# A change to a kernel

A Trainium2 kernel in raw Bass. Each change is traced through the code before it is run; then its result is given, and at the end why.

## The inputs

From the reference program:

~~~python
kernel_name = 'mk_perceiver_d2_seqx_r2_ca94e5'
~~~

The reference program's inputs, by name, type and shape:

~~~text
x: float32 [16, 64, 512]
ctx_1024: float32 [16, 512, 512]
mask_S2_ik0: int32 [512]
L0_xattn_qkv_w: float32 [1536, 512]
L0_xattn_proj_w: float32 [512, 512]
L0_xattn_proj_b: float32 [512]
L0_attn_Wq: float32 [512, 512]
L0_attn_bq: float32 [512]
L0_attn_Wk: float32 [512, 512]
L0_attn_bk: float32 [512]
L0_attn_Wv: float32 [512, 512]
L0_attn_bv: float32 [512]
L0_attn_Wp: float32 [32, 32]
L0_ffn_k0: bool [1024, 2048]
L0_ffn_k1: bool [2048, 2048]
L0_ffn_k2: bool [2048, 512]
L0_ffn_s0: float32 []
L0_ffn_s1: float32 []
L0_ffn_s2: float32 []
L1_xattn_Wq: float32 [512, 512]
L1_xattn_bq: float32 [512]
L1_xattn_Wk: float32 [512, 512]
L1_xattn_bk: float32 [512]
L1_xattn_Wv: float32 [512, 512]
L1_xattn_bv: float32 [512]
L1_attn_Wq: float32 [512, 1024]
L1_attn_bq: float32 [1024]
L1_attn_Wk: float32 [512, 1024]
L1_attn_bk: float32 [1024]
L1_attn_Wv: float32 [512, 1024]
L1_attn_bv: float32 [1024]
L1_attn_Wo: float32 [1024, 512]
L1_attn_bo: float32 [512]
L1_ffn_clip_x: float32 [1]
L1_ffn_clip_down: float32 [1]
L1_ffn_w_gate: float32 [1408, 512]
L1_ffn_w_up: float32 [1408, 512]
L1_ffn_w_down: float32 [512, 1408]
~~~

## The kernel

This version passes the check below. Parts that the changes do not touch are left out, as marked.

~~~python
from contextlib import ExitStack
import numpy as np
import concourse.bass as bass
from concourse import mybir
F32 = mybir.dt.float32
F32R = mybir.dt.float32r
F16 = mybir.dt.float16
BF16 = mybir.dt.bfloat16
U8 = mybir.dt.uint8
I32 = mybir.dt.int32
ALU = mybir.AluOpType
ACT = mybir.ActivationFunctionType
AX_X = mybir.AxisListType.X
P = 128
D = 512
KC = D // P
BATCH, SEQ = 16, 64
# ... lines 18 to 41 left out
class Front:
    def __init__(self, core, stack, tag):
        sb = lambda n, s, d=F32: core.sbuf(stack, f"{tag}_{n}", s, d)
# ... lines 45 to 55 left out
    def reserve_around(sb, name, slots, shape):
        sb(f"{name}_stats", [P, 24])
        slots.append(sb("k_diag2", shape))
        sb(f"{name}_columns", [P, 4 * KC * P])
class HeadWeights:
    def __init__(self, core, stack, tag, m_hi, m_lo, wqT, wk_raw, wv_raw, wk_hi, wq_hi, wk_lo, wv_lo, io, scale):
        sb = lambda n, s, d=F32: core.sbuf(stack, f"{tag}_{n}", s, d)
        sem = lambda n: core.sem(stack, f"{tag}_{n}")
        self.core, self.io, self.scale = core, io, scale
# ... lines 65 to 71 left out
        self.spread = sb("spread", [P, 4])
# ... lines 73 to 83 left out
    def load(self, sp):
        io, rows = self.io, lambda w: w.rearrange("(c p) n -> p c n", p=P)
# ... lines 86 to 89 left out
        io = self.io
# ... lines 91 to 140 left out
def cross_attention(core, block, tag, front, qw_sb, kw_sb, m_hi, m_lo, ctx_rows, ctx_cols, qw, kw, vw, out_bias, scale, mask=None, proj=None,
# ... lines 142 to 146 left out
    PT = 2 * P
    with ExitStack() as st:
        sb = lambda n, s, d=F32: core.sbuf(st, f"{tag}_{n}", s, d)
# ... lines 150 to 182 left out
        qT = sb("qT", [P, KC, PT])
# ... lines 184 to 199 left out
        bank = core.bank
        S_BANK = ET_BANK = AT_BANK = [0, 1]
        X_BANK = O_BANK = [2, 3]
# ... lines 203 to 228 left out
        s_done = sem("s_done")
# ... lines 230 to 323 left out
        def _(pe):
# ... lines 325 to 373 left out
            def turn(i, last):
                for s in range(2):
                    pe.wait_ge(ct_in[s], 32 * i + 32)
                    for k in range(KC):
                        if s == 0 and k % 2 == 0:
                            pe.wait_ge(qT_ok, 2 * i + k // 2 + 1)
                        for b in range(2):
                            tokens = slice(s * P + b * SEQ, s * P + (b + 1) * SEQ)
# ... lines 382 to 461 left out
        def _(act):
# ... lines 463 to 467 left out
            def copy_queries(n, half):
# ... lines 469 to 471 left out
                else:
                    for a in range(2):
                        c = 2 * half + a
                        ins = act.activation(qT[:, c, :], bank[Q_BANK[half]][:, a * PT:(a + 1) * PT], ACT.Identity,
                                             bias=u_col[:, c:c + 1], scale=scale)
# ... lines 477 to 489 left out
            def turn(i, last, first=False):
# ... lines 491 to 493 left out
                for s in range(2):
                    act.wait_ge(max_ok, 2 * i + s + 1)
                    scores = bank[S_BANK[s]] if proj is not None else clipped[s]
                    act.activation(e_sb[s][:, :], scores[:, :], ACT.Exp, bias=small[s][:, 0:1],
                                   accum_out=small[s][:, 1:2]).then_inc(e_ok, 1)
# ... lines 499 to 545 left out
        def _(dve):
            as_chunks = lambda ps: ps.rearrange("p (k n) -> p k n", k=KC)
            def layernorm(first, n):
# ... lines 549 to 555 left out
                for s in range(2):
                    dve.tensor_scalar(xn[s][:, :], xres[:, first + s, :], mv[:, s, 0:1], mv[:, s, 3:4],
                                      ALU.subtract, ALU.mult).then_inc(xn_ok, 1)
            def split_x(n):
                for s in range(2):
                    dve.wait_ge(xhi_ok, 2 * n + s + 1)
                    at = slice(s * P, (s + 1) * P)
# ... lines 563 to 593 left out
            if proj is None:
# ... lines 595 to 597 left out
                dve.tensor_scalar(row0[:, :], bank[7][:, KC:KC + 1], scale, None, ALU.mult).then_inc(dve_prep, 1)
# ... lines 599 to 603 left out
            def turn(i, last, first=False):
# ... lines 605 to 607 left out
                for s in range(2):
                    if proj is None:
                        dve.wait_ge(s_done, 2 * i + s + 1)
# ... lines 611 to 616 left out
                    else:
                        dve.wait_ge(s_done, 2 * i + s + 1)
                        dve.tensor_reduce(small[s][:, 0:1], bank[S_BANK[s]][:, :], AX_X, ALU.max, negate=True).then_inc(max_ok, 1)
# ... lines 620 to 626 left out
                for s in range(2):
                    dve.wait_ge(e_ok, 2 * i + s + 1)
                    dve.reciprocal(small[s][:, 2:3], small[s][:, 1:2]).then_inc(rinv_ok, 1)
                    if proj is not None:
                        dve.wait_ge(eT_done, 2 * i + s + 1)
                        dve.tensor_tensor(eT[s][:, :, :], as_chunks(bank[ET_BANK[s]][:, :]),
                                          mask_sb[:, :].rearrange("p (k o) -> p k o", o=1).to_broadcast([P, MC, P]),
                                          ALU.mult).then_inc(eT_ok, 1)
# ... lines 635 to 655 left out
                if proj is not None:
                    for s in range(2):
                        dve.wait_ge(o_ok, 2 * i + s + 1)
                        rows = o_sb[s][:, :, :, :].rearrange("p k b n -> p k (b n)")
                        dve.tensor_copy(o_hi[s][:, :, :], rows).then_inc(ohi_ok, 1)
                        dve.wait_ge(ohi_ok, 2 * i + s + 1)
                        dve.tensor_tensor(o_lo[s][:, :, :], rows, o_hi[s][:, :, :].bitcast(F32), ALU.subtract).then_inc(olo_ok, 1)
# ... lines 663 to 680 left out
        def _(pool):
            def rstd(n):
                pool.wait_ge(var_ok, 2 * n + 2)
                pool.tensor_tensor(mv[:, :, 2], mv[:, :, 1], core.eps[:, 0:1].to_broadcast([P, 2]), ALU.add).then_inc(rstd_ok, 1)
                pool.wait_ge(rstd_ok, 2 * n + 1)
                pool.tensor_tensor(mv[:, :, 3], mv[:, :, 2], core.minus_half[:, 0:1].to_broadcast([P, 2]), ALU.pow).then_inc(rstd_ok, 1)
            if biases is not None:
                pool.wait_ge(small_in, 16 * n_small)
                pool.memset(ones[:, :], 1.0).then_inc(prep, 1)
                for n, (mix, weights, by) in enumerate(((q_mix, qw_sb, bk_sb), (k_mix, kw_sb, bq_sb))):
                    for k in range(KC):
# ... lines 692 to 695 left out
                        pool.tensor_scalar(part[:, :], weights[:, k, :], by[:, k:k + 1], None, ALU.mult).then_inc(mix_ok, 1)
# ... lines 697 to 700 left out
                pool.tensor_tensor(b_mix[:, :], bq_sb[:, :], bk_sb[:, :], ALU.mult).then_inc(mix_ok, 1)
# ... lines 702 to 729 left out
class Rounding:
    def __init__(self, core, stack, io):
        nc = core.nc
        I = io["f1_wg"].shape[0]
        IC = I // P
        self.I, self.IC = I, IC
# ... lines 736 to 751 left out
        for rows, cols, kept in ((io["f1_wg"], io["f1_wgT"], self.gate), (io["f1_wu"], io["f1_wuT"], self.up)):
            parts = [{"width": half, "span": I, "at": slice(h * half, (h + 1) * half), "src": cols[k * P:(k + 1) * P, h * half:(h + 1) * half],
                      "dst": kept[:, k, h * half:(h + 1) * half]} for k in range(KC) for h in range(2)]
            self.matrices.append({"rows": [rows[c * P:(c + 1) * P, :] for c in range(IC)], "parts": parts})
        parts = [{"width": D, "span": D, "at": slice(0, D), "src": io["f1_wdT"][c * P:(c + 1) * P, :], "dst": self.down[:, c, :]} for c in range(IC)]
        self.matrices.append({"rows": [io["f1_wd"][c * P:(c + 1) * P, :] for c in range(KC)], "parts": parts})
# ... lines 758 to 766 left out
def head_attention(core, block, tag, heads, front, weights, x_done, sign_weights, sign_inputs, sign_scales):
    nc = core.nc
    xres, ident = core.xres, core.ident
    HD = D // heads
    PT = 2 * P
# ... lines 772 to 774 left out
    with ExitStack() as st:
        sb = lambda n, s, d=F32: core.sbuf(st, f"{tag}_{n}", s, d)
        sem = lambda n: core.sem(st, f"{tag}_{n}")
        bq_col, bk_col, bk_spread, out_bias, spread = weights.bq_col, weights.bk_col, weights.bk_spread, weights.out_bias, weights.spread
        wk_hi, wq_hi, wv_hi = weights.wk_hi, weights.wq_hi, weights.wv_hi
# ... lines 780 to 786 stand in the diff
        nmax = [sb(f"nmax{s}", [P, heads]) for s in range(2)]
        total = [sb(f"total{s}", [P, heads]) for s in range(2)]
# ... lines 789 to 793 left out
        scales_in, sgn, out_scale = sign_scales
        s_abs = sb("s_abs", [P, 4])
        bank = core.bank
        K_BANK = [4, 5]
        Q_BANK = [0, 1]
        S_BANK = [[0, 1], [2, 3]]
        F_BANK = [4, 5]
        V_BANK = [6, 7]
        X_BANK = [0, 1]
        PT_BANK = [4, 5]
        AV_BANK = [6, 7]
        set_ok = sem("set_ok")
        scales_loaded = sem("scales_loaded")
        stats_ok, var_ok, rstd_ok, xn_ok = front.stats_ok, front.var_ok, front.rstd_ok, front.xn_ok
# ... lines 808 to 816 left out
        s_done = sem("s_done")
# ... lines 818 to 844 left out
        def _(pe):
            def transpose_x(n):
                for s in range(2):
                    pe.wait_ge(xn_ok, 2 * (FIRST + n) + s + 1)
                    for k in range(KC):
                        mm = pe.transpose(bank[X_BANK[s]][:, k * P:(k + 1) * P], xn[s][:, k * P:(k + 1) * P], ident[:, :])
# ... lines 851 to 857 left out
            def project_transposed(banks, hi, lo, done, split=None):
                for g in range(2):
                    for a in range(2):
                        c = 2 * g + a
                        for m, (l, r) in enumerate(((hi, xT_hi), (lo, xT_hi), (hi, xT_lo))):
                            if split is not None and c == 0 and m == 2:
                                pe.wait_ge(xlo_ok, split)
                            for k in range(KC):
                                mm = pe.matmul(bank[banks[g]][:, a * PT:(a + 1) * PT], l[:, k, c * P:(c + 1) * P], r[:, k, :],
                                               start=(m == 0 and k == 0), stop=(m == 2 and k == KC - 1), skip_group_check=True)
                    mm.then_inc(done, 1)
            def project_values(s):
                for m, (l, r) in enumerate(((xT_hi, wv_hi), (xT_hi, wv_lo), (xT_lo, wv_hi))):
                    for k in range(KC):
# ... lines 872 to 884 stand in the diff
                if s == 1:
                    pe.wait_ge(pT_ok, 4 * i + n + 1)
# ... lines 887 to 889 left out
            def attend(i, s):
                pe.wait_ge(v0_ok if s == 0 else v1_ok, i + 1)
# ... lines 892 to 898 stand in the diff
                mm.then_inc(av_done, 1)
            def turn(i, first, last):
                if first:
                    pe.wait_ge(weights.lo_ok, 2 + KC)
                pe.wait_ge(xhi_ok, 2 * (FIRST + i) + 2)
                project_transposed(K_BANK, wk_hi, wk_lo, k_done, 2 * (FIRST + i) + 2)
# ... lines 905 to 921 stand in the diff
                transpose_weights(i, 0, 0)
                transpose_weights(i, 0, 1)
# ... lines 924 to 935 left out
        def _(act):
            act.preload_act_table(ACT.Exp)
            def copy_x(n):
                for s in range(2):
                    act.wait_ge(xT_done, 2 * (FIRST + n) + s + 1)
                    act.copy(xT_hi[:, :, s * P:(s + 1) * P], as_chunks(bank[X_BANK[s]][:, :])).then_inc(xhi_ok, 1)
# ... lines 942 to 957 stand in the diff
                ins.then_inc(k0_ok, 1)
                for g in range(2):
                    act.wait_ge(q_done, 2 * i + g + 1)
                    for a in range(2):
                        c = 2 * g + a
                        ins = act.activation(qT[:, c, :], bank[Q_BANK[g]][:, a * PT:(a + 1) * PT], ACT.Identity,
                                             bias=bq_col[:, c:c + 1])
# ... lines 965 to 980 left out
        def _(dve):
# ... lines 982 to 988 left out
            def normalise_x(first, n):
                dve.wait_ge(rstd_ok, 2 * (FIRST + n) + 2)
                for s in range(2):
                    dve.tensor_scalar(xn[s][:, :], xres[:, first + s, :], mv[:, s, 0:1], mv[:, s, 3:4],
                                      ALU.subtract, ALU.mult).then_inc(xn_ok, 1)
            def split_x(n):
                for s in range(2):
                    dve.wait_ge(xhi_ok, 2 * (FIRST + n) + s + 1)
                    at = slice(s * P, (s + 1) * P)
# ... lines 998 to 1004 stand in the diff
                dve.wait_ge(v_done, done)
                if first:
# ... lines 1007 to 1015 left out
            def attended(i, s):
                dve.wait_ge(e_ok, 4 * i + 2 * s + 2)
                dve.reciprocal(total[s][:, :], total[s][:, :]).then_inc(rt_ok, 1)
                dve.wait_ge(rt_ok, 2 * i + s + 1)
                dve.wait_ge(av_done, 2 * i + s + 1)
                dve.tensor_tensor(att[:, :].rearrange("p (h e) -> p h e", e=HD), bank[AV_BANK[s]][:, :].rearrange("p (h e) -> p h e", e=HD),
                                  total[s][:, :].rearrange("p (h o) -> p h o", o=1).to_broadcast([P, heads, HD]),
                                  ALU.mult).then_inc(att_ok, 1)
# ... lines 1024 to 1027 left out
            def sign_scale_steps():
                dve.wait_ge(scales_loaded, 16)
                dve.tensor_scalar(sgn[:, :], scales_in[:, 0:2], 0.0, 2.0, ALU.is_ge, ALU.mult).then_inc(sc, 1)
                dve.tensor_scalar(s_abs[:, 0:3], scales_in[:, :], -1.0, None, ALU.mult).then_inc(sc, 1)
                dve.wait_ge(sc, 2)
                dve.tensor_scalar(sgn[:, 0:1], sgn[:, 0:1], -1.0, SIGN_SHIFTS[0], ALU.add, ALU.mult).then_inc(sc, 1)
                dve.tensor_scalar(sgn[:, 1:2], sgn[:, 1:2], -1.0, SIGN_SHIFTS[1], ALU.add, ALU.mult).then_inc(sc, 1)
                dve.tensor_tensor(s_abs[:, 0:2], s_abs[:, 0:2], scales_in[:, 0:2], ALU.max).then_inc(sc, 1)
                dve.wait_ge(sc, 5)
                dve.tensor_tensor(s_abs[:, 3:4], s_abs[:, 0:1], s_abs[:, 1:2], ALU.mult).then_inc(sc, 1)
                dve.wait_ge(sc, 6)
                dve.tensor_scalar(out_scale[:, :], s_abs[:, 3:4], scales_in[:, 2:3], 4.0 * 2.0 / (SIGN_SHIFTS[0] * SIGN_SHIFTS[1]),
                                  ALU.mult, ALU.mult).then_inc(sc, 1)
                dve.wait_ge(sc, 7)
            def turn(i, first, last):
                if not last:
                    statistics(2 * i + 2, i + 1)
# ... lines 1045 to 1051 stand in the diff
                ins.then_inc(k1_ok, 1)
                _, upper, lower, expanded, _ = sign_weights
                dve.wait_ge(bits_in, 32)
                dve.tensor_tensor(expanded[:, i, :], upper[:, i, :], lower[:, i, :], ALU.subtract).then_inc(sign_ok, 1)
                negative_maxima(i, 0, 0)
                negative_maxima(i, 0, 1)
# ... lines 1058 to 1060 left out
                negative_maxima(i, 1, 0)
                if not first:
                    for s in range(2):
                        at = bass.ts(2 * i + s - 2, P)
                        dve.wait_ge(fhi_ok, 2 * i + s - 1)
                        dve.tensor_tensor(fT_lo[:, :, at], as_chunks(bank[F_BANK[s]][:, :]), fT_hi[:, :, at],
                                          ALU.subtract).then_inc(flo_ok, 1)
                negative_maxima(i, 1, 1)
# ... lines 1069 to 1096 left out
        def _(pool):
            def rstd(n):
                pool.wait_ge(var_ok, 2 * (FIRST + n) + 2)
                pool.tensor_tensor(mv[:, :, 2], mv[:, :, 1], core.eps[:, 0:1].to_broadcast([P, 2]), ALU.add).then_inc(rstd_ok, 1)
                pool.wait_ge(rstd_ok, 2 * (FIRST + n) + 1)
                pool.tensor_tensor(mv[:, :, 3], mv[:, :, 2], core.minus_half[:, 0:1].to_broadcast([P, 2]), ALU.pow).then_inc(rstd_ok, 1)
            def normalise_signs(n, again):
                pool.wait_ge(fvar_ok, 2 * n + 2)
                pool.tensor_tensor(fmv[:, :, 2], fmv[:, :, 1], core.eps[:, 0:1].to_broadcast([P, 2]), ALU.add).then_inc(frstd_ok, 1)
                pool.wait_ge(frstd_ok, 2 * n + 1)
                pool.tensor_tensor(fmv[:, :, 3], fmv[:, :, 2], core.minus_half[:, 0:1].to_broadcast([P, 2]), ALU.pow).then_inc(frstd_ok, 1)
                pool.wait_ge(frstd_ok, 2 * n + 2)
                for s in range(2):
                    if again:
                        pool.wait_ge(fT_done, 2 * n + s - 1)
                    pool.tensor_scalar(fn[s][:, :], xres[:, 2 * n + s, :], fmv[:, s, 0:1], fmv[:, s, 3:4],
                                       ALU.subtract, ALU.mult).then_inc(fn_ok, 1)
# ... lines 1114 to 1129 left out
class RotaryFront:
    def __init__(self, core, tag, heads, io, scale):
        F = io["s1_wv"].shape[1]
        FC = F // P
        NB = F // D
        AB = 2
        PT = 2 * P
        self.heads, self.F, self.FC, self.NB, self.scale, self.tag = heads, F, FC, NB, scale, tag
        with ExitStack() as early:
# ... lines 1139 to 1142 left out
            first("over_v_hi", [P, KC, F])
            self.wo_raw = first("wo_raw", [P, FC, D])
# ... lines 1145 to 1158 stand in the diff
            self.qT = sb("qT", [P, 4, AB, PT])
            self.pair = sb("pair", [P, 2, PT])
            self.v_diag = sb("v_diag", [P, 2, heads // 2, 2, F // heads])
            self.kT = sb("kT", [P, 4, AB, PT])
            self.nmax = [sb(f"nmax{s}", [P, heads]) for s in range(2)]
            self.total = [sb(f"total{s}", [P, heads]) for s in range(2)]
# ... lines 1165 to 1172 left out
            self.spread = sb("spread", [P, 4])
# ... lines 1174 to 1187 left out
        rows = lambda w: w.rearrange("(c p) n -> p c n", p=P)
# ... lines 1189 to 1194 left out
        cols = lambda t, n: t[:, :, n * D:(n + 1) * D]
# ... lines 1196 to 1220 left out
    def scale_bias(self, dve):
        dve.wait_ge(self.small_in, 16 * self.N_SMALL)
        dve.tensor_scalar(self.bq_col[:, :], self.bq_col[:, :], self.scale, None, ALU.mult).then_inc(self.scaled_ok, 1)
# ... lines 1224 to 1237 left out
class FfnFront:
    def __init__(self, core, tag, weights, clips):
        self.core, self.weights, self.clips, self.tag = core, weights, clips, tag
        I, IC = weights.I, weights.IC
        HT = TOKENS // 2
# ... lines 1243 to 1270 left out
        self.bank = [core.bank[n] for n in (2, 3, 2, 3, 6, 7, 2, 3)]
# ... lines 1272 to 1323 left out
    def normalise(self, dve, n, t):
# ... lines 1325 to 1327 left out
        dve.tensor_scalar(self.xn[t % 6][:, :], self.core.xres[:, t, :], self.mv[:, t, 0:1], self.rstd[:, t:t + 1],
                          ALU.subtract, ALU.mult).then_inc(self.xn_ok, 1)
        dve.wait_ge(self.xn_ok, t + 1)
        dve.tensor_reduce(self.a_rows[:, t:t + 1], self.xn[t % 6][:, :], AX_X, ALU.max, apply_absolute_value=True).then_inc(self.rowmax_ok, 1)
    def centre_last(self, dve):
# ... lines 1333 to 1339 left out
        dve.tensor_tensor(self.a_rows[:, t:t + 1], self.a_rows[:, t:t + 1], self.rstd[:, t:t + 1], ALU.mult).then_inc(self.rowmax_ok, 1)
# ... lines 1341 to 1345 left out
def rotary_attention(core, block, rot, front, x_done, scale, ffn, finished):
    xres, ident = core.xres, core.ident
    heads, F, NB, FC = rot.heads, rot.F, rot.NB, rot.FC
    HD = F // heads
    GROUPS = 4
    AB = FC // GROUPS
    PT = 2 * P
# ... lines 1353 to 1356 left out
    KD = len(rot.k_diag)
    with ExitStack() as st:
# ... lines 1359 to 1361 left out
        aT_hi, aT_lo, qT, kT, pair, v_diag, k_diag = rot.aT_hi, rot.aT_lo, rot.qT, rot.kT, rot.pair, rot.v_diag, rot.k_diag
        e_sb, pT, nmax, total = rot.e_sb, rot.pT, rot.nmax, rot.total
        bq_col, bk_col, bv_row, out_bias = rot.bq_col, rot.bk_col, rot.bv_row, rot.out_bias
        tables, mask_sb, ident_b, spread = rot.tables, rot.mask_sb, rot.ident_b, rot.spread
# ... lines 1366 to 1368 left out
        bank = core.bank
        S_BANK = [[0, 1], [2, 3]]
        PROJ_BANK = [6, 7, 2, 3]
        FIRST_BANK = [4, 5, 0, 1]
# ... lines 1373 to 1375 left out
        AT_BANK = [[0, 1], [4, 5]]
        X_BANK = [2, 3]
# ... lines 1378 to 1388 left out
        s_done = sem("s_done")
# ... lines 1390 to 1411 left out
        def _(sp):
            sp.wait_ge(q_done, GROUPS * TURNS)
            ffn.load(sp)
        @block.tensor
        def _(pe):
# ... lines 1417 to 1422 left out
            def project_transposed(i, first, hi, lo, done, split, groups=range(GROUPS), banks=PROJ_BANK):
                for g in groups:
                    n = first + g
                    pe.wait_ge(lo_ok, split + (1 if g < 2 else 2))
                    if n >= 4:
                        pe.wait_ge(k_read, GROUPS * i + n - 3)
                    for a in range(2):
                        c = g + GROUPS * a
                        for m, (l, r) in enumerate(((hi, xT_hi), (lo, xT_hi), (hi, xT_lo))):
                            for k in range(KC):
                                mm = pe.matmul(bank[banks[n % 4]][:, a * PT:(a + 1) * PT], l[:, k, c * P:(c + 1) * P], r[:, k, :],
                                               start=(m == 0 and k == 0), stop=(m == 2 and k == KC - 1), skip_group_check=True)
                    mm.then_inc(done, 1)
            def project_values(s, banks):
                for n in banks:
                    cols = slice(n * D, (n + 1) * D)
                    for m, (l, r) in enumerate(((xT_hi, wv_hi), (xT_hi, wv_lo), (xT_lo, wv_hi))):
                        for k in range(KC):
                            mm = pe.matmul(bank[V_BANK[s][n]][:, :], l[:, k, s * P:(s + 1) * P], r[:, k, cols],
                                           start=(m == 0 and k == 0), stop=(m == 2 and k == KC - 1))
                    mm.then_inc(v_done, 1)
            def open_scores(s):
                for n in range(NB):
                    pe.matmul(bank[S_BANK[s][n]][:, :], ident_b[:, :], mask_sb[:, :, :].rearrange("p a b -> p (a b)"),
# ... lines 1447 to 1461 stand in the diff
                    pe.wait_ge(e_ok, 4 * i + 2 * s + n + 1)
                    for j in range(4):
                        mm = pe.transpose(bank[PT_BANK[n]][:, j * P:(j + 1) * P], e_sb[n][:, j * P:(j + 1) * P], ident[:, :])
                    mm.then_inc(pT_done, 1)
            def attend(i, s):
                pe.wait_ge(att_ok, NB * (2 * i + s + 1))
                pe.wait_ge(v_ok, 2 * i + s + 1)
# ... lines 1469 to 1475 stand in the diff
                                           v_diag[:, b, m, :, :].rearrange("p a e -> p (a e)"), start=True, stop=True, skip_group_check=True)
                mm.then_inc(av_done, 1)
# ... lines 1478 to 1497 left out
            def turn(i, first, last=False):
                project_transposed(i, 0, wk_hi, wk_lo, k_done, 0, range(1, GROUPS), FIRST_BANK if first else PROJ_BANK)
                if first:
                    pe.wait_ge(*x_done)
                project_transposed(i, GROUPS, wq_hi, wq_lo, q_done, NB)
# ... lines 1503 to 1506 left out
                pe.wait_ge(q_read, GROUPS * i + 1)
                project_values(0, (0,))
# ... lines 1509 to 1519 stand in the diff
                transpose_weights(i, 0, (1,))
                attend(i, 0)
# ... lines 1522 to 1550 left out
        def _(act):
            def copy_x(n):
                for s in range(2):
                    act.wait_ge(xT_done, 2 * n + s + 1)
                    act.copy(xT_hi[:, :, s * P:(s + 1) * P], as_chunks(bank[X_BANK[s]][:, :])).then_inc(xhi_ok, 1)
            def turn(i, first, last=False):
                for m, (done, read, col, by) in enumerate(((k_done, k_read, bk_col, 1.0), (q_done, q_read, bq_col, scale))):
                    for g in range(GROUPS):
                        act.wait_ge(done, GROUPS * i + g + 1)
                        if 4 * m + g > 0:
                            act.wait_ge(prod_ok, 8 * i + 4 * m + g)
                        for a in range(2):
                            c = g + GROUPS * a
                            at = (FIRST_BANK if first and m == 0 else PROJ_BANK)[g]
                            ins = act.activation(pair[:, a, :], bank[at][:, a * PT:(a + 1) * PT], ACT.Identity,
                                                 bias=col[:, c:c + 1], scale=by)
# ... lines 1567 to 1577 left out
                    for n in range(NB):
                        act.copy(aT_hi[:, 4 * n:4 * n + 4, :], as_chunks(bank[AT_BANK[s][n]][:, :])).then_inc(aT_ok, 1)
                for s in range(2):
# ... lines 1581 to 1589 stand in the diff
                    copy_weights(s)
                if last:
                    ffn.copy(act, 0)
# ... lines 1593 to 1607 left out
        def _(dve):
            def layernorm(first, n):
# ... lines 1610 to 1616 left out
                for s in range(2):
                    dve.tensor_scalar(xn[s][:, :], xres[:, first + s, :], mv[:, s, 0:1], mv[:, s, 3:4],
                                      ALU.subtract, ALU.mult).then_inc(xn_ok, 1)
            def split_x(n):
                for s in range(2):
                    dve.wait_ge(xhi_ok, 2 * n + s + 1)
                    at = slice(s * P, (s + 1) * P)
                    dve.tensor_tensor(xT_lo[:, :, at], as_chunks(bank[X_BANK[s]][:, :]),
                                      xT_hi[:, :, at].bitcast(F32), ALU.subtract).then_inc(xlo_ok, 1)
# ... lines 1626 to 1628 left out
            def copy_values(i, s, banks=range(NB)):
                for n in banks:
                    dve.wait_ge(v_done, NB * (2 * i + s) + n + 1)
                    for b in range(2):
                        for a in range(2):
                            half = slice(SEQ * b, SEQ * (b + 1))
                            pairs = lambda ap: ap.rearrange("p (m a e) -> p m a e", a=2, e=HD)[:, :, a, :]
                            dst = v_diag[SEQ * a:SEQ * (a + 1), b, n * HB // 2:(n + 1) * HB // 2, a, :]
                            ins = dve.tensor_tensor(dst, pairs(bank[V_BANK[s][n]][half, :]), pairs(bv_row[half, n * D:(n + 1) * D]), ALU.add)
# ... lines 1638 to 1644 stand in the diff
                dve.wait_ge(e_ok, 4 * i + 2 * s + 2)
                dve.reciprocal(total[s][:, :], total[s][:, :]).then_inc(rt_ok, 1)
                dve.wait_ge(rt_ok, 2 * i + s + 1)
                dve.wait_ge(av_done, 2 * i + s + 1)
                for n in range(NB):
                    dve.tensor_tensor(att[:, n * D:(n + 1) * D].rearrange("p (h e) -> p h e", e=HD),
                                      bank[AV_BANK[n]][:, :].rearrange("p (h e) -> p h e", e=HD),
                                      total[s][:, HB * n:HB * (n + 1)].rearrange("p (h o) -> p h o", o=1).to_broadcast([P, HB, HD]),
                                      ALU.mult).then_inc(att_ok, 1)
# ... lines 1654 to 1667 left out
            def turn(i, first, last=False):
                next_first = (2 * i + 2) % TILES
                table = lambda n: tables[:, n:n + 1, :].to_broadcast([P, 8, SEQ])
                flat = lambda ap: ap.rearrange("p a (t n) -> p (a t) n", n=SEQ)
                def spread_keys(s, g):
                    n = 4 * s + g
                    if n >= KD:
# ... lines 1675 to 1683 stand in the diff
                        spread_keys(0, n - 4)
                    dve.wait_ge(*((k_read, GROUPS * i + n + 1) if n < GROUPS else (q_read, GROUPS * i + n - GROUPS + 1)))
                    if n:
                        dve.wait_ge(rope_ok, 8 * i + n)
                    for t in range(2):
                        ins = dve.tensor_tensor(flat(prods[t]), flat(pair[:, :, :]), table(t), ALU.mult)
                    ins.then_inc(prod_ok, 1)
# ... lines 1691 to 1699 stand in the diff
                copy_values(i, 0, (1,))
                negative_maxima(i, 1, 0)
                negative_maxima(i, 1, 1)
# ... lines 1703 to 1742 left out
        def _(pool):
            def rstd(n):
                pool.wait_ge(var_ok, 2 * n + 2)
                pool.tensor_tensor(mv[:, :, 2], mv[:, :, 1], core.eps[:, 0:1].to_broadcast([P, 2]), ALU.add).then_inc(rstd_ok, 1)
                pool.wait_ge(rstd_ok, 2 * n + 1)
                pool.tensor_tensor(mv[:, :, 3], mv[:, :, 2], core.minus_half[:, 0:1].to_broadcast([P, 2]), ALU.pow).then_inc(rstd_ok, 1)
# ... lines 1749 to 1768 left out
def sign_mlp(core, block, tag, w0_sb, bits, xT_hi, xT_lo, w1, w2, sgn, out_scale, bits_read, finished, rounding):
# ... lines 1770 to 1774 left out
    HT = TOKENS // HALVES
    RAW = KC
    PART_TURNS = tuple((2 * n, 2 * n + 1) for n in range(13)) + ((26,), (), ())
    with ExitStack() as st:
        sb = lambda n, s, d=F32: core.sbuf(st, f"{tag}_{n}", s, d)
# ... lines 1780 to 1827 left out
        rows = [(m, c) for m in range(2) for c in range(len(matrices[m]["rows"]))]
# ... lines 1829 to 1831 left out
        def _(sp):
            sp.wait_ge(bits_read, KC)
            def load_rows(first, last, n_long):
                for n in range(first, last):
# ... lines 1836 to 1838 left out
                    sp.dma_start(row_slots[n % RAW][:, :], matrices[m]["rows"][c]).then_inc(row_in[n % RAW], 16)
                if n_long is not None:
                    if n_long:
                        sp.wait_ge(lmax_ok, n_long)
                    sp.dma_start(long_slot[:, :], matrices[2]["rows"][n_long]).then_inc(long_in, 16)
# ... lines 1844 to 1941 left out
        def _(dve):
# ... lines 1943 to 1949 left out
            def split_last():
                for s in range(2):
                    dve.wait_ge(xhi_ok, s + 1)
                    at = slice((TILES - 2 + s) * P, (TILES - 1 + s) * P)
# ... lines 1954 to 2046 left out
def quantized_ffn(core, block, ffn, out):
    xres, weights = core.xres, ffn.weights
    IC = weights.IC
    HALVES, HT = 2, TOKENS // 2
# ... lines 2051 to 2053 left out
    HD = D // 2
    BLOCKS = [(0, 0), (1, 0), (0, 1), (1, 1)] + [(i, s) for i in range(2, IC) for s in range(HALVES)]
    with ExitStack() as st:
# ... lines 2057 to 2093 left out
        def _(sp):
# ... lines 2095 to 2100 left out
            for n in range(2):
                cols = slice(n * HD, (n + 1) * HD)
# ... lines 2103 to 2107 left out
        def _(pe):
# ... lines 2109 to 2128 left out
            def spread_maxima(n):
                pe.wait_ge(amax_ok, n + 1)
                pe.transpose(core.bank[0][:, n * P:(n + 1) * P], a_max[:, n:n + 1].to_broadcast([P, P]), core.ident[:, :]).then_inc(spread_done, 1)
# ... lines 2132 to 2164 left out
        def _(act):
# ... lines 2166 to 2168 left out
            for s in range(HALVES):
# ... lines 2170 to 2172 left out
                for k in range(KC):
                    at = slice(s * HT, (s + 1) * HT)
                    act.activation(xT[:, k, at], xT[:, k, at], ACT.Identity, bias=plus_round[:, 0:1], scale=a_inv[:, 0:1]).then_inc(xr_a, 1)
# ... lines 2176 to 2182 left out
            for t, chunks in PIECES[1:]:
                part = inner[:, chunks, t * P:(t + 1) * P]
                act.activation(part, part, ACT.Identity, bias=plus_round[:, 0:1], scale=a_inv[:, 1:2]).then_inc(hr_a, 1)
        @block.vector
        def _(dve):
            dve.wait_ge(rowmax_ok, TILES)
            dve.tensor_reduce(a_max[:, 0:1], a_rows[:, :], AX_X, ALU.max).then_inc(amax_ok, 1)
            def activation_step(n):
# ... lines 2191 to 2194 left out
                dve.scalar_tensor_tensor(a_step[:, n:n + 1], clip_s[:, n:n + 1], 1.0 / QMAX, a_all[:, n:n + 1], ALU.mult, ALU.mult).then_inc(astep_ok, 1)
# ... lines 2196 to 2199 left out
            for n in range(HALVES * KC):
                k, at = n % KC, slice(n // KC * HT, (n // KC + 1) * HT)
                dve.wait_ge(xr_a, n + 1)
                dve.tensor_scalar(xT_q[:, k, at], xT[:, k, at], ROUND - QMAX - 1.0, ROUND, ALU.max, ALU.subtract).then_inc(xr_b, 1)
                dve.wait_ge(xr_b, n + 1)
                dve.tensor_scalar(xT_q[:, k, at], xT_q[:, k, at], QMAX, None, ALU.min).then_inc(xq_ok, 1)
                if n == KC - 1:
                    for m in range(2):
                        dve.tensor_scalar(steps[m][:, :], weights.w_step[m], a_step[:, 0:1], None, ALU.mult).then_inc(steps_ok, 1)
            dve.wait_ge(steps_ok, 2)
            def multiply(n):
# ... lines 2211 to 2213 left out
                dve.scalar_tensor_tensor(inner[:, i, s * HT:(s + 1) * HT], u_bank[n % 2][:, :], steps[1][:, i:i + 1], silu[n % 2][:, :],
                                         ALU.mult, ALU.mult).then_inc(h_ok, 1)
# ... lines 2216 to 2231 left out
            def scale_outputs(t):
                dve.wait_ge(y_done, t + 1)
                dve.scalar_tensor_tensor(y32[t], x_bank[t % 2][:, :], a_step[:, 1:2], d_row[:, :], ALU.mult, ALU.mult).then_inc(y_ok, 1)
            def scale_half(n):
                cols = slice(n * HD, (n + 1) * HD)
                dve.wait_ge(half_done, n + 1)
                dve.scalar_tensor_tensor(y32[TILES - 1][:, cols], half_bank[n][:, 0:HD], a_step[:, 1:2], d_row[:, cols],
                                         ALU.mult, ALU.mult).then_inc(half_ok, 1)
                dve.wait_ge(half_ok, n + 1)
                dve.tensor_tensor(xres[:, TILES - 1, cols], xres[:, TILES - 1, cols], y32[TILES - 1][:, cols], ALU.add).then_inc(sum_ok, 1)
            dve.wait_ge(row_in, 16)
            for n, (t, chunks) in enumerate(PIECES):
                at = slice(t * P, (t + 1) * P)
                part, rounded = inner[:, chunks, at], inner_q[:, chunks, at]
                if n == 0:
                    dve.tensor_scalar(part, part, a_inv[:, 1:2], ROUND, ALU.mult, ALU.add).then_inc(first_ok, 1)
# ... lines 2248 to 2267 left out
def program(nc, io):
    with ExitStack() as stack:
        core = Core(nc)
        core.xres = core.sbuf(stack, "xres", [P, TILES, D])
        core.ident = core.sbuf(stack, "ident", [P, P])
        core.minus_half = core.sbuf(stack, "minus_half", [P, 1])
        core.eps = core.sbuf(stack, "eps", [P, 1])
        core.stats = core.sbuf(stack, "stats", [P, TILES, 6])
        core.spare = core.sbuf(stack, "spare", [P, 8])
        core.bank = [core.psum(stack, f"bank{n}", [P, D]) for n in range(8)]
        core.identity_b = io["identity_b"]
        core.spread = io["spread"]
        rows = lambda w: w.rearrange("(c p) n -> p c n", p=P)
# ... lines 2281 to 2313 left out
        finished, core.sems = core.sems, []
        freed = sign_mlp(core, block, "f0", w0, upper, *sign_inputs, io["f0_w1"], io["f0_w2"], sgn, out_scale, bits_read, finished, rounding)
        sign_stack.close()
        mlp_finished, core.sems = core.sems, []
# ... lines 2318 to 2337 left out
def layout(inp):
# ... lines 2339 to 2348 left out
    io = {
# ... lines 2350 to 2356 left out
        "x0_pw": c(np.asarray(inp["L0_xattn_proj_w"]).T),
        "x0_pb": c(np.asarray(inp["L0_xattn_proj_b"])),
        "identity": np.eye(P, dtype=np.float32),
        "identity_b": np.eye(P, dtype=bf16),
# ... lines 2361 to 2371 left out
    io["f1_clips"] = c(np.concatenate([w("L1_ffn_clip_x"), w("L1_ffn_clip_down")]))
# ... lines 2373 to 2376 left out
    io["f0_w2"] = c(k2.reshape(hc, P, D).transpose(1, 0, 2).reshape(P, -1))
    io["f0_scales"] = c(np.stack([np.asarray(inp[f"L0_ffn_s{n}"]) for n in range(3)]))
# ... lines 2379 to 2385 stand in the diff
    io["rope"] = c(np.stack([np.cos(angle), np.sin(angle)], axis=1).astype(np.float32))
    return io
OUT = "out_0_dram"
def kernel(**inputs):
# ... lines 2390 to 2393 left out
    io = {n: nc.dram_tensor(f"in_{n}_dram", a.shape, mybir.dt.from_np(a.dtype), kind="ExternalInput").ap() for n, a in arrays.items()}
    io["out"] = nc.dram_tensor(OUT, (TOKENS, D), F32, kind="ExternalOutput").ap()
# ... lines 2396 to 2398 left out
~~~

## The check

Each version is built for the chip and then run in the instruction-level simulator with its race detector on. The run must end, and the outputs must be finite and agree with the reference within bounds. A version can fail by a data race, a semaphore race, a deadlock, NaN or inf, wrong values, a read of memory that it has not written, or a refusal by the build. The simulator fills memory that was never written with NaN and refuses most reads of bytes that still belong to an earlier tile.

## Change 1, to the kernel above

~~~diff
--- before.py
+++ after.py
@@ -780,7 +780,7 @@
         wk_lo, wq_lo, wv_lo = weights.wk_lo, weights.wq_lo, weights.wv_lo
         stats, mv, xn, xT_hi, xT_lo = front.stats, front.mv, front.xn, front.xT_hi, front.xT_lo
         qT = sb("qT", [P, KC, PT])
-        k_diag = sb("k_diag", [P, KC, 4, 4, SEQ])
+        k_diag = sb("k_diag", [P, KC, 4, 2, SEQ])
         v_diag = [sb(f"v_diag{s}", [P, 2, PAIRS, 2, HD]) for s in range(2)]
         e_sb = [[sb(f"e{s}{n}", [P, 8 * SEQ]) for n in range(2)] for s in range(2)]
         pT = [[sb(f"pT{s}{n}", [P, 4, P]) for n in range(2)] for s in range(2)]
@@ -872,13 +872,16 @@
                         mm = pe.matmul(bank[V_BANK[s]][:, :], l[:, k, s * P:(s + 1) * P], r[:, k, :],
                                        start=(m == 0 and k == 0), stop=(m == 2 and k == KC - 1))
                 mm.then_inc(v_done, 1)
-            def scores(s, n):
-                for g in (2 * n, 2 * n + 1):
-                    cols = slice((g % 2) * 4 * SEQ, (g % 2 + 1) * 4 * SEQ)
+            def scores(s, groups):
+                pe.nop(nofuse=True)
+                for g in groups:
+                    cols = slice(g * 2 * SEQ, (g + 1) * 2 * SEQ)
                     for b in range(2):
                         tokens = slice(s * P + b * SEQ, s * P + (b + 1) * SEQ)
-                        mm = pe.matmul(bank[S_BANK[s][n]][SEQ * b:SEQ * (b + 1), cols], qT[:, g, tokens],
-                                       k_diag[:, g, 2 * s + b, :, :].rearrange("p j n -> p (j n)"), start=True, stop=True, skip_group_check=True)
+                        for n in range(2):
+                            rows = slice(n * SEQ, (n + 1) * SEQ)
+                            mm = pe.matmul(bank[S_BANK[s][n]][SEQ * b:SEQ * (b + 1), cols], qT[rows, g, tokens],
+                                           k_diag[rows, g, 2 * s + b, :, :].rearrange("p j n -> p (j n)"), start=True, stop=True, skip_group_check=True)
                 mm.then_inc(s_done, 1)
             def transpose_weights(i, s, n):
                 pe.wait_ge(e_ok, 4 * i + 2 * s + n + 1)
@@ -892,7 +895,7 @@
                 for n in range(2):
                     pe.wait_ge(pT_ok, 4 * i + 2 * s + n + 1)
                     for j in range(4):
-                        m = 4 * n + j
+                        m = 2 * j + n
                         for b in range(2):
                             mm = pe.matmul(bank[AV_BANK[s]][SEQ * b:SEQ * (b + 1), 2 * m * HD:(2 * m + 2) * HD], pT[s][n][:, j, SEQ * b:SEQ * (b + 1)],
                                            v_diag[s][:, b, m, :, :].rearrange("p a e -> p (a e)"), start=True, stop=True, skip_group_check=True)
@@ -905,17 +908,17 @@
                 project_transposed(Q_BANK, wq_hi, wq_lo, q_done)
                 pe.wait_ge(k0_ok, i + 1)
                 pe.wait_ge(q_read, 2 * i + 1)
-                scores(0, 0)
+                scores(0, (0, 1))
                 pe.wait_ge(k1_ok, i + 1)
                 pe.wait_ge(q_read, 2 * i + 2)
-                scores(0, 1)
+                scores(0, (2, 3))
                 if not first:
                     transpose_signs(i - 1)
                 if not first:
                     pe.wait_ge(att_ok, 2 * i)
                 project_values(0)
-                scores(1, 0)
-                scores(1, 1)
+                scores(1, (0, 1))
+                scores(1, (2, 3))
                 project_values(1)
                 if not first:
                     pe.wait_ge(flo_ok, 2 * i)
@@ -942,16 +945,16 @@
             def exponentials(i, s, n):
                 act.wait_ge(max_ok, 4 * i + 2 * s + n + 1)
                 for j in range(8):
-                    h = 8 * n + j
+                    at, h = 8 * n + j, 4 * (j // 2) + 2 * n + j % 2
                     ins = act.activation(e_sb[s][n][:, j * SEQ:(j + 1) * SEQ], bank[S_BANK[s][n]][:, j * SEQ:(j + 1) * SEQ], ACT.Exp,
-                                         bias=nmax[s][:, h:h + 1], accum_out=total[s][:, h:h + 1])
+                                         bias=nmax[s][:, at:at + 1], accum_out=total[s][:, h:h + 1])
                 ins.then_inc(e_ok, 1)
             act.wait_ge(weights.prep_dve, 3)
             act.wait_ge(x_done, TILES + 2)
             def turn(i, first, last):
                 act.wait_ge(k_done, 2 * i + 1)
                 for c in range(2):
-                    for j in range(4):
+                    for j in range(2):
                         ins = act.activation(k_diag[:, c, :, j, :],
                                              bank[K_BANK[0]][:, c * PT:(c + 1) * PT].rearrange("p (t n) -> p t n", n=SEQ),
                                              ACT.Identity, bias=bk_spread[:, c, j:j + 1], scale=spread[:, j:j + 1])
@@ -998,7 +1001,7 @@
                     dve.tensor_tensor(xT_lo[:, :, at], as_chunks(bank[X_BANK[s]][:, :]),
                                       xT_hi[:, :, at].bitcast(F32), ALU.subtract).then_inc(xlo_ok, 1)
             def negative_maxima(i, s, n):
-                dve.wait_ge(s_done, 4 * i + 2 * s + n + 1)
+                dve.wait_ge(s_done, 4 * i + 2 * s + 2)
                 dve.tensor_reduce(nmax[s][:, 8 * n:8 * n + 8], bank[S_BANK[s][n]][:, :].rearrange("p (j k) -> p j k", j=8),
                                   AX_X, ALU.max, negate=True).then_inc(max_ok, 1)
             def copy_values(s, done, copied, first):
@@ -1045,7 +1048,7 @@
                 dve.wait_ge(k_done, 2 * i + 2)
                 for a in range(2):
                     c = 2 + a
-                    for j in range(4):
+                    for j in range(2):
                         ins = dve.tensor_scalar(k_diag[:, c, :, j, :],
                                                 bank[K_BANK[1]][:, a * PT:(a + 1) * PT].rearrange("p (t n) -> p t n", n=SEQ),
                                                 bk_col[:, c:c + 1], spread[:, j:j + 1], ALU.add, ALU.mult)
@@ -1145,14 +1148,15 @@
             first("over_k_hi", [P, KC, F])
             Front.reserve(first, "raw_over_front")
             first("over_o_hi", [P, FC, D])
-            self.k_diag = [first(f"k_diag{n}", [P, AB, 2, 4 * SEQ]) for n in range(2)]
+            diagonals = [first(f"k_diag{n}", [P, 2, AB, 2, 2 * SEQ]) for n in range(2)]
         with ExitStack() as early:
             sb = lambda n, s, d=F32: core.sbuf(early, f"{tag}_{n}", s, d)
             self.wk_lo, self.wq_lo, self.wq_hi, self.wv_lo = (sb(n, [P, KC, F], F32R) for n in ("wk_lo", "wq_lo", "wq_hi", "wv_lo"))
             self.wv_hi = sb("wv_hi", [P, KC, F], F32R)
             self.wo_lo = sb("wo_lo", [P, FC, D], F32R)
             self.wk_hi = sb("wk_hi", [P, KC, F], F32R)
-            Front.reserve_around(sb, "over_front", self.k_diag, [P, AB, 2, 4 * SEQ])
+            Front.reserve_around(sb, "over_front", diagonals, [P, 2, AB, 2, 2 * SEQ])
+            self.k_diag = [two[:, n, :, :, :] for two in diagonals for n in range(2)]
             self.wo_hi = sb("wo_hi", [P, FC, D], F32R)
             self.aT_hi = sb("aT_hi", [P, FC, P], F32R)
             self.aT_lo = sb("aT_lo", [P, FC, P], F32R)
@@ -1447,15 +1451,17 @@
                               start=True, stop=False, skip_group_check=True)
             def scores(i, s, groups):
                 for g in groups:
-                    at = bank[S_BANK[s][g // 2]]
-                    cols = slice((g % 2) * 4 * SEQ, (g % 2 + 1) * 4 * SEQ)
+                    cols = slice(g * 2 * SEQ, (g + 1) * 2 * SEQ)
                     pe.wait_ge(kd_ok, 8 * i + 4 * s + g + 1)
                     pe.wait_ge(rope_ok, 8 * i + GROUPS + g + 1)
+                    pe.nop(nofuse=True)
                     for a in range(AB):
                         for b in range(2):
                             tokens = slice(s * P + b * SEQ, s * P + (b + 1) * SEQ)
-                            mm = pe.matmul(at[SEQ * b:SEQ * (b + 1), cols], qT[:, g, a, tokens], k_diag[(4 * s + g) % KD][:, a, b, :],
-                                           start=False, stop=(a == AB - 1), skip_group_check=True)
+                            for n in range(2):
+                                rows = slice(n * SEQ, (n + 1) * SEQ)
+                                mm = pe.matmul(bank[S_BANK[s][n]][SEQ * b:SEQ * (b + 1), cols], qT[rows, g, a, tokens],
+                                               k_diag[(4 * s + g) % KD][rows, a, b, :], start=False, stop=(a == AB - 1), skip_group_check=True)
                     mm.then_inc(s_done, 1)
             def transpose_weights(i, s, banks):
                 for n in banks:
@@ -1469,7 +1475,7 @@
                 for n in range(2):
                     pe.wait_ge(pT_ok, 4 * i + 2 * s + n + 1)
                     for j in range(4):
-                        m = 4 * n + j
+                        m = 2 * j + n
                         cols = slice(2 * m % HB * HD, (2 * m % HB + 2) * HD)
                         for b in range(2):
                             mm = pe.matmul(bank[AV_BANK[2 * m // HB]][SEQ * b:SEQ * (b + 1), cols], pT[n][:, j, SEQ * b:SEQ * (b + 1)],
@@ -1509,11 +1515,10 @@
                 pe.wait_ge(k_read, GROUPS * (i + 1))
                 pe.wait_ge(x_ok, 2 * i + 1)
                 open_scores(0)
-                scores(i, 0, (0, 1))
+                scores(i, 0, range(GROUPS))
                 pe.wait_ge(q_read, GROUPS * (i + 1))
                 open_scores(1)
                 project_values(0, (1,))
-                scores(i, 0, (2, 3))
                 scores(i, 1, (0, 1))
                 transpose_weights(i, 0, (0,))
                 scores(i, 1, (2, 3))
@@ -1581,9 +1586,9 @@
                     for n in range(2):
                         act.wait_ge(max_ok, 4 * i + 2 * s + n + 1)
                         for j in range(8):
-                            h = 8 * n + j
+                            at, h = 8 * n + j, 4 * (j // 2) + 2 * n + j % 2
                             ins = act.activation(e_sb[n][:, j * SEQ:(j + 1) * SEQ], bank[S_BANK[s][n]][:, j * SEQ:(j + 1) * SEQ], ACT.Exp,
-                                                 bias=nmax[s][:, h:h + 1], accum_out=total[s][:, h:h + 1])
+                                                 bias=nmax[s][:, at:at + 1], accum_out=total[s][:, h:h + 1])
                         ins.then_inc(e_ok, 1)
                     if last and s == 1:
                         ffn.squash_clips(act)
@@ -1638,7 +1643,7 @@
                     if n == NB - 1:
                         ins.then_inc(v_ok, 1)
             def negative_maxima(i, s, n):
-                dve.wait_ge(s_done, 8 * i + 4 * s + 2 * n + 2)
+                dve.wait_ge(s_done, 8 * i + 4 * s + GROUPS)
                 dve.tensor_reduce(nmax[s][:, 8 * n:8 * n + 8], bank[S_BANK[s][n]][:, :].rearrange("p (j k) -> p j k", j=8),
                                   AX_X, ALU.max, negate=True).then_inc(max_ok, 1)
             def normalise(i, s):
@@ -1675,9 +1680,9 @@
                         dve.wait_ge(s_done, 8 * i + n - KD + 1)
                     for a in range(AB):
                         ins = dve.tensor_tensor(
-                            k_diag[n % KD][:, a, :, :].rearrange("p b (j n) -> p b j n", j=4),
-                            kT[:, g, a, s * P:(s + 1) * P].rearrange("p (b o n) -> p b o n", o=1, n=SEQ).to_broadcast([P, 2, 4, SEQ]),
-                            spread[:, :].rearrange("p (b j o) -> p b j o", b=1, o=1).to_broadcast([P, 2, 4, SEQ]), ALU.mult)
+                            k_diag[n % KD][:, a, :, :].rearrange("p b (j n) -> p b j n", j=2),
+                            kT[:, g, a, s * P:(s + 1) * P].rearrange("p (b o n) -> p b o n", o=1, n=SEQ).to_broadcast([P, 2, 2, SEQ]),
+                            spread[:, 0:2].rearrange("p (b j o) -> p b j o", b=1, o=1).to_broadcast([P, 2, 2, SEQ]), ALU.mult)
                     ins.then_inc(kd_ok, 1)
                 for n in range(2 * GROUPS):
                     if n in (4, 5, 6):
@@ -1691,9 +1696,9 @@
                 copy_values(i, 0, (0,))
                 spread_keys(0, 3)
                 dve.wait_ge(rope_ok, 8 * i + 8)
-                negative_maxima(i, 0, 0)
                 spread_keys(1, 0)
                 spread_keys(1, 1)
+                negative_maxima(i, 0, 0)
                 negative_maxima(i, 0, 1)
                 spread_keys(1, 2)
                 spread_keys(1, 3)
@@ -2379,7 +2384,7 @@
     p = np.arange(P)
     past = np.arange(SEQ)[None, :] <= (p % SEQ)[:, None]
     io["past"] = c(np.broadcast_to(np.where(past, 0.0, -1e30).astype(bf16)[:, None, :], (P, 8, SEQ)))
-    io["spread"] = (p[:, None] // 32 == np.arange(4)[None, :]).astype(np.float32)
+    io["spread"] = (p[:, None] % 64 // 32 == np.arange(4)[None, :]).astype(np.float32)
     half = 32
     inv = np.float32(1.0) / np.float32(10000.0) ** (np.float32(2.0) * np.arange(half, dtype=np.float32) / np.float32(64))
     angle = (np.arange(SEQ, dtype=np.float32)[None, :] * inv[p % half][:, None]).astype(np.float32)
~~~

### Trace

1. Hunks in order.
 - head `k_diag`: `[P, KC, 4, 4, SEQ]` becomes `[P, KC, 4, 2, SEQ]`.
 - head `scores`: takes `groups`, adds `pe.nop(nofuse=True)`. Each group issues K=64 matmuls for n = 0, 1 into both banks of `S_BANK[s]`, at columns `g*128`.
 - head `attend`: `m = 2 * j + n`.
 - head PE `turn`: `scores(0, (0, 1))`, `scores(0, (2, 3))`, likewise for s = 1. Waits on `k0_ok`, `q_read`, `k1_ok` stay where they were.
 - head `exponentials`: `at` indexes `nmax`, `h` indexes `total`. The `k_diag` fill uses two j, on ACT and on DVE.
 - head `negative_maxima`: waits `s_done` 4i+2s+2.
 - rotary `k_diag`: three allocations, each viewed as two slots.
 - rotary `scores`: same row split. `attend` gets the same `m`, and PE `turn` runs all four groups of s = 0 together.
 - rotary exponentials, `negative_maxima` wait, `spread_keys` shapes, DVE order.
 - host `spread`: `p % 64 // 32`.

2. Head numbering in head attention. Does column, bank and head agree? Host `spread` column j is 1 where p % 64 // 32 == j. With `rows` of half n, chunk g and block j, the channels are 128g + 64n + 32j, which is head 4g + 2n + j. The score sits at bank column (2g+j)*64, so the ACT index is j' = 2g+j and `h = 4 * (j // 2) + 2 * n + j % 2` gives 4g+2n+j. First: n=0, j'=0 gives 0. Middle: n=1, j'=3 gives 4+2+1 = 7. Last: n=1, j'=7 gives 12+2+1 = 15. Transposed block j of `pT[s][n]` holds heads 4j+2n and 4j+2n+1, pair 2j+n, which equals the new `m`. `nmax` is written at 8n..8n+7 and read at `at = 8 * n + j`. Consistent.

3. Row tiles and banks. The Trainium skill's PSUM page says different row tiles may not write one bank at the same time. In head `scores`, rows 0:64 write only `S_BANK[s][0]` and rows 64:128 only `S_BANK[s][1]`; b picks output partitions 0:64 or 64:128, a different column tile. Within a group no bank gets two row tiles.

4. What else lives in the banks of `scores(0, ...)`? In head attention `Q_BANK = [0, 1]` and `S_BANK = [[0, 1], [2, 3]]`, so `S_BANK[0]` shares both banks with the query projection. `project_transposed(Q_BANK, ...)` puts chunks 0, 1 in bank 0 (g = 0) and chunks 2, 3 in bank 1 (g = 1). ACT evacuates them in order: `for g in range(2): act.wait_ge(q_done, 2 * i + g + 1)`, then two activations reading `bank[Q_BANK[g]]` into `qT`.

5. How did the old code guard this? `pe.wait_ge(q_read, 2 * i + 1)` preceded `scores(0, 0)`, which wrote `S_BANK[0][0]` = bank 0 only. `pe.wait_ge(q_read, 2 * i + 2)` preceded `scores(0, 1)`, which wrote bank 1 only. The two thresholds 2i+1 and 2i+2 match one increment per g; the increment line itself is left out, directly after the printed activation.

6. New order, i = 0. PE passes `k0_ok` >= 1 and `q_read` >= 1, then runs `scores(0, (0, 1))`. For g = 0, b = 0, n = 1 it writes `bank[S_BANK[0][1]]` = bank 1, partitions 0:64, columns 0:128; g = 1 writes columns 128:256, and b = 1 the other partitions. ACT at that moment has finished bank 0 and is about to do g = 1: `bank[Q_BANK[1]][:, 0:256]` for c = 2 and `256:512` for c = 3. Those first 256 columns are exactly what PE overwrites.

7. Could another wait order it? `k0_ok` i+1 is incremented on ACT before the query loop, so it says nothing about g = 1. `k1_ok` and `q_read` 2i+2 are waited on only after the first `scores` call. `q_done` 2i+2 only releases ACT to read. The new `pe.nop(nofuse=True)` carries no wait. So nothing printed orders PE's write of bank 1 after ACT's read of it, and the same holds on every turn i. By the skill's PSUM page a TensorE write against a ScalarE read in one bank and quadrant is also a collision. This is an unordered conflict, and ACT could read scores in place of q.

8. The `s_done` counts in head attention: two per s, four per turn. `negative_maxima(i, 0, 0)` waits 4i+2. PE reaches it after `k1_ok`, which DVE increments just above that call, and after `q_read` 2i+2, which needs `q_done` already issued. For s = 1, threshold 4i+4 follows both `scores(1, ...)` calls, with `att_ok` 2i before them from the previous turn. No cycle appears.

9. Rotary banks. `open_scores(0)` and all groups of s = 0 use banks 0 and 1, after `pe.wait_ge(k_read, GROUPS * (i + 1))`; `FIRST_BANK` holds keys in 0, 1 on the first turn and `PROJ_BANK` is 6, 7, 2, 3. Banks 2, 3 of s = 1 are opened only after `q_read` GROUPS*(i+1). Here both banks are free before either is written.

10. Rotary deadlock question. PE now needs `kd_ok` 8i+4 before `project_values(0, (1,))`. DVE does `spread_keys(0, 3)` after `copy_values(i, 0, (0,))`, which needs only `project_values(0, (0,))`, issued earlier on PE. DVE's `copy_values(i, 0, (1,))` comes after the maxima of s = 0, which need `s_done` 8i+4, now issued before that projection. No cycle in the printed lines.

11. Rotary `k_diag` slots: three allocations viewed as six, so KD = 6. Per allocation 2*2*2*128 = 1024 floats replaces 2*2*256 = 1024, no growth. n = 6, 7 wait `s_done` 8i+1, 8i+2 before reusing slots 0, 1. On the next turn n = 0..5 carry no wait, but `negative_maxima(i, 1, 0)` on DVE already waited 8i+8. The list is built after `reserve_around` appends the third allocation. Safe.

12. Weighing. The index remapping, rotary order and slots hold. The fault is in head attention: the first score groups write bank 1 under a wait that covers only bank 0's query read. The conflict exists on every turn regardless of timing, so the race detector should report it before any output comparison. Wrong values would be the later consequence. Forecast: a data race between PE's scores in bank 1 and ACT's query read of bank 1.

Verdict before the run: it fails with a data race (chance of passing: 4 in 100).

### Result

The version failed with a data race.

~~~text
PsumBankConflict: PSUM bank conflict (core 0): Activation READ(bank1) and the earlier PE WRITE(bank1) both use PSUM bank 1, partitions 0-31, and nothing orders them: the earlier instruction is PE instruction #759 and engine Activation is only synchronized with PE instructions through #753.
Prior Instruction I-1129 :  PE Matmult out=[dt.float32@bank1_set+128:[[512, 64], [1, 128]]] in=[dt.float32@s0_k_diag_set+131584:[[2048, 64], [1, 128]], dt.float32@s0_qT_set+65792:[[1024, 64], [1, 64]]] start_tensor_calc=True stop_tensor_calc=True tile_size=(64, 64) tile_position=(64, 0) 
Current Instruction I-1796 : ACT Activation wait:S[s0_q_done]>=2 out=[dt.float32@s0_qT_set+512:[[1024, 128], [1, 256]]] in=[dt.float32@bank1_set:[[512, 128], [1, 256]], dt.float32@s0_bq_col_set+2:[[4, 128], [1, 1]], 1, 0] func=ActivationFunctionType.Identity 
~~~

## Trying a fix

Steps 6 and 7 found it: PE #759 is n = 1, g = 1, b = 0, writing `bank1_set+128`; the Activation is c = 2, reading `bank1_set`. The first `scores` call needs `q_read` 2i+2, because every group now writes both banks.

~~~diff
--- before.py
+++ after.py
@@ -908,5 +908,5 @@
                 project_transposed(Q_BANK, wq_hi, wq_lo, q_done)
                 pe.wait_ge(k0_ok, i + 1)
-                pe.wait_ge(q_read, 2 * i + 1)
+                pe.wait_ge(q_read, 2 * i + 2)
                 scores(0, (0, 1))
                 pe.wait_ge(k1_ok, i + 1)
~~~

Both query reads now precede the first write of banks 0 and 1. ACT needs only `q_done` 2i+2 for the second read, and PE issued that earlier, so no cycle arises; the later equal wait is harmless. The remaining risk is in rotary `attend`: n = 0 now reaches both `AV_BANK` entries before the second `pT_ok` wait, and the line that sets those banks is left out. A pass is likely. Chance of passing: 85 in 100.

The patched version passed the check.

The run confirms that `q_read` 2i+2 before the first `scores` call orders both query reads ahead of both banks; the patched version was not run on a chip. The patch cures the fault and keeps the row split. It gives up the overlap of the first two score groups with the second query read. The later equal wait is now redundant. The `AV_BANK` worry was a guess at left-out lines, and no conflict there was reported.

## Why change 1 failed

The skill's PSUM page gives the rule: a TensorE write and a ScalarE read of one bank and quadrant must be ordered. Before the change `scores(0, 0)` wrote bank 0 alone, and the second `q_read` wait stood before any score matmul touched bank 1. A chip could go wrong too (not run): scores could replace unread q, or a simultaneous access raises `PSUM_COLLISION`.

The trace in hindsight. The forecast was right. Step 6 decided it by setting the g = 1 write against the c = 2 read, and step 7 then ruled out the other printed waits.

These counts from steps 2, 8 and 11 hold when recounted: the head numbering, 4 `s_done` per head turn, 1024 floats per partition in each rotary allocation before and after, and KD = 6.

Step 5 leaned on the left-out `q_read` increment and said so. Steps 8 and 9 also rest partly on unprinted code, the body of `transpose_signs` and the rotary `V_BANK`. The patched version keeps the rotary hunks and passed the check with them, though no run tested them alone.

To carry over. When a loop is reordered so that each step writes several PSUM banks instead of one, recheck every wait that guarded a single bank, against any other buffer sharing those banks and its remaining reads and writes.
